# Patch-token mLSTM and Mamba layers with expert and routed feed-forward networks

A Trainium2 kernel in raw Bass, and a series of changes to it. Each change is traced through the code, then its result is given.

The kernel holds a batch of 4 sequences of 1104 padded columns in on-chip memory and runs an mLSTM layer with experts, then a Mamba layer and a routed feed-forward. In the Mamba part, `softplus` produces `dt` in three column groups of 368, and `split` breaks `dt` and `dt` times the input into three bf16-sized parts that the sync queue copies into `stack`. The scan then runs 12 segments of 16 steps: TensorE spreads input rows into PSUM banks 2 and 3 and step rows into banks 4 to 7, ScalarE takes the exponential in place, VectorE forms `bx` and scans into `hbuf`, GpSimd forms `hcbuf`, and TensorE sums the outputs in banks 0 and 1. The rings `hbuf`, `hcbuf` and `bx` have four slots each and lie in `work`, the memory that `softplus` uses through `soft`. Named semaphores with explicit counts order the engines.

## The inputs

The reference program's inputs, by name, type and shape:

~~~text
x: float32 [4, 64, 128, 64]
txt: float32 [4, 77, 64]
L0_tok_W: float32 [64, 1152]
L0_attn_Wq: float32 [64, 64]
L0_attn_bq: float32 [64]
L0_attn_Wk: float32 [64, 64]
L0_attn_bk: float32 [64]
L0_attn_Wv: float32 [64, 64]
L0_attn_bv: float32 [64]
L0_attn_Wg: float32 [64, 192]
L0_attn_bg: float32 [192]
L0_attn_input_bias: float32 [64]
L0_attn_norm_scale: float32 [64]
L0_ffn_Wr: float32 [64, 8]
L0_ffn_br: float32 [8]
L0_ffn_W1: float32 [8, 64, 64]
L0_ffn_b1: float32 [8, 64]
L0_ffn_g1: float32 [8, 64]
L0_ffn_be1: float32 [8, 64]
L0_ffn_m1: float32 [8, 64]
L0_ffn_v1: float32 [8, 64]
L0_ffn_W2: float32 [8, 64, 64]
L0_ffn_b2: float32 [8, 64]
L0_ffn_g2: float32 [8, 64]
L0_ffn_be2: float32 [8, 64]
L0_ffn_m2: float32 [8, 64]
L0_ffn_v2: float32 [8, 64]
L0_ffn_Wo: float32 [8, 64, 64]
L0_ffn_bo: float32 [8, 64]
L1_attn_W_in: float32 [256, 64]
L1_attn_conv_w: float32 [128, 4]
L1_attn_conv_b: float32 [128]
L1_attn_W_xproj: float32 [80, 128]
L1_attn_W_dt: float32 [128, 16]
L1_attn_b_dt: float32 [128]
L1_attn_A_log: float32 [128, 32]
L1_attn_D: float32 [128]
L1_attn_W_out: float32 [64, 128]
L1_attn_W_ff1: float32 [32, 64]
L1_attn_b_ff1: float32 [32]
L1_attn_W_ff2: float32 [64, 32]
L1_attn_b_ff2: float32 [64]
L1_ffn_attention_mask: float32 [8, 1, 1, 1024]
L1_ffn_wr: float32 [64, 1]
L1_ffn_br: float32 [1]
L1_ffn_w1: float32 [64, 256]
L1_ffn_b1: float32 [256]
L1_ffn_w2: float32 [256, 64]
L1_ffn_b2: float32 [64]
~~~

## The kernel

This version passes the check below. Parts that the changes do not touch are left out, as marked.

~~~python
import math
from contextlib import ExitStack
import numpy as np
import concourse.bass as bass
from concourse import mybir
F32 = mybir.dt.float32
BF16 = mybir.dt.bfloat16
ALU = mybir.AluOpType
ACT = mybir.ActivationFunctionType
AX_X = mybir.AxisListType.X
B, C, T, V = 4, 64, 128, 64
D = 64
PATCH, STRIDE, PAD = 16, 8, 8
NP_ = (T + PAD - PATCH) // STRIDE + 1
NF = PATCH // 2 + 1
assert PATCH == 2 * STRIDE and T == NP_ * STRIDE
RH = STRIDE // 2
TXT = 77
TOK = V * NP_
S = TOK + TXT
NPAIR = B // 2
L = 16
NC = -(-S // L)
SP = NC * L
NG = 3
G = SP // NG
CG = NC // NG
HC = 64 // L
E = 8
DI, DS, DTR, KC = 128, 32, 16, 4
NSEG = B * NG
NRING = 4
DB = 32
NQ = DB // (128 // DS)
NSTEP = DI // (128 // DS) // 2
NJ = DI // DB
HM = 32
HF = 256
KEEP = max(1, int(0.5 * S)) - 1
NT = -(-S // 128)
LAST = S - 128 * (NT - 1)
LASTP = SP - 128 * (NT - 1)
RMS_SCALE = 2.0 ** -30
EDGE = 2.0 ** -7
SQS = 3.0 ** -0.5
assert G <= 512 and NC % NG == 0 and SP == NG * G
OG = 7
NOG = -(-D // OG)
WEIGHTS = [("Wq", 128), ("Wk", 128), ("Wv", 128), ("Wi", 128), ("Wf", 128), ("Wo", 128), ("Wr", E), ("ebias", 128),
# ... lines 50 to 53 left out
EXPERTS = [("E1", E * 128), ("E2", E * 128), ("E3", E * 128)]
COLS = ["bq", "bk", "bv", "bi", "bf", "bo", "ib", "ns", "br", "conv_b", "b_dt", "Dm", "ff1b", "ff2b", "b1a", "b1b", "b_dt_low"]
BN = ["b1", "b2", "g1", "g2", "be1", "be2", "m1", "m2", "v1", "v2"]
def places(sizes):
    at, out = 0, {}
    for name, n in sizes:
        out[name] = (at, n)
        at += n
    return out, at
def build(nc, x, txt, wdft, wts, wexp, bn, out, dbg=None):
    lay, nw = places(WEIGHTS)
    elay, ne = places(EXPERTS)
    with ExitStack() as ctx:
        def sb(name, shape, dt=F32):
            return ctx.enter_context(nc.sbuf_tensor(name, shape, dt))
        sems = {}
        def s(name):
            if name not in sems:
                sems[name] = ctx.enter_context(nc.semaphore(name))
            return sems[name]
        PS = ctx.enter_context(nc.psum_tensor("PS", [128, 8, 512], F32))
        W_ = sb("weights", [128, nw])
        def w(name):
            a, n = lay[name]
            return W_[:, a:a + n]
        def col(name):
            a = lay["cols"][0] + COLS.index(name)
            return W_[:, a:a + 1]
        H = sb("hidden", [128, NPAIR, SP])
# ... lines 83 to 100 left out
        dram_decay = nc.dram_tensor("decay_rows", [NPAIR, 2, D * NC], F32, kind="Internal").ap()
# ... lines 102 to 108 left out
        WV = [P4, P8]
        ve, dfw, hr = P1, P5, P6
        DBC = big[:, 0:NPAIR * D * NC].rearrange("p (a n) -> p a n", a=NPAIR)
        UM = big[:, NPAIR * D * NC:].rearrange("p (a n) -> p a n", a=NPAIR)
# ... lines 113 to 120 left out
        INTER_BANKS = (4, 5, 0, 1, 2, 3)
        CB = 512 // (2 * L)
        IB = -(-(NC - 1) // CB)
        NL = NPAIR * L
        EW = big[:, 0:ne]
        def ew(name, e):
            a = elay[name][0] + e * 128
            return EW[:, a:a + 128]
        def twin(a, i):
            return a.rearrange("p a t -> p (a t)")[:, i * NPAIR * G:(i + 1) * NPAIR * G].rearrange("p (a t) -> p a t", a=NPAIR)
# ... lines 131 to 141 left out
        def batch_array(i, b):
            return big[:, (4 * i + b) * SP:(4 * i + b + 1) * SP]
        assert 16 * SP <= 2 * NPAIR * D * NC
        B4, C4 = (pool_[:, a:a + 2].rearrange("p s a t -> p (s a t)") for a in (1, 3))
        def b4(seg):
            return B4[:, (seg % B) * SP + (seg // B) * G:(seg % B) * SP + (seg // B + 1) * G]
        def c4(seg):
            return C4[:, (seg % B) * SP + (seg // B) * G:(seg % B) * SP + (seg // B + 1) * G]
        pick = Wt[0:3 * DB, 0:NQ * 64].bitcast(BF16)
        win_tap = Wt[:, NQ * 64:NQ * 64 + KC * DI]
        stack_own = sb("spread_rows", [128, 2, NJ * G])
        stack = [[a.rearrange("p (j t) -> p j t", j=NJ) for a in two]
                 for two in ((stack_own[:, 0], stack_own[:, 1]),
                             (P1.rearrange("p a t -> p (a t)")[:, 0:NJ * G], P10.rearrange("p a t -> p (a t)")[:, 0:NJ * G]))]
        rest = [[m.rearrange("p a t -> p (a t)")[:, (NJ + i) * G:(NJ + i + 1) * G] for i in range(2)] for m in (P1, P10)]
        def high(a):
            return a.bitcast(BF16).rearrange("p (t two) -> p t two", two=2)[:, :, 1]
        diagD = sb("D_diagonal", [128, 128])
        work = pool_[:, 5:9].rearrange("p s a t -> p (s a t)")
        dlo = [P10.rearrange("p a t -> p (a t)")[:, i * 2 * G:(i + 1) * 2 * G].rearrange("p (b t) -> p b t", b=2) for i in range(2)]
        def soft(i, k):
            a = (i * 2 + k % 2 if i < 2 else 2 + i) * B * G
            return work[:, a:a + B * G].rearrange("p (b t) -> p b t", b=B)
        def pair_of(i, p):
            return big[:, (4 * i + 2 * p) * SP:(4 * i + 2 * p + 2) * SP].rearrange("q (b t) -> q b t", b=2)
        def ring(i):
            n = 2 * NRING * G
            return [work[:, i * n:(i + 1) * n].rearrange("p (c h t) -> p c h t", c=NRING, h=2)[:, c] for c in range(NRING)]
        hbuf, hcbuf, bx = ring(0), ring(1), ring(2)
        carry = sb("scan_carry", [128, B * DS])
        STACKED = 16 * 2 * 3 * NJ
        def at(i, seg):
            a = (4 * i + seg % B) * SP + (seg // B) * G
            return big[:, a:a + G]
        def at_k(i, k):
            return big[:, 4 * i * SP:4 * (i + 1) * SP].rearrange("p (b t) -> p b t", b=B)[:, :, k * G:(k + 1) * G]
        TOK_BANKS = ((0, 1, 2), (3, 6, 7), (4, 5, 6), (7, 0, 1))
        wrow = [(P5, P6)[b // 2][:, b % 2] for b in range(B)]
        hid = [P7, P8, P9, P10]
        RES = big[:, 0:B * NT * D].rearrange("p (b j d) -> p b j d", b=B, j=NT)
        beats = [big[:, 4096 + i * 640:4096 + i * 640 + SP // 2].bitcast(BF16) for i in range(3)]
        later = Wt[:, 0:SP]
        ROWS = [(128, [(b, 4 * i + j) for j in range(4)]) for b in range(B) for i in range(2)] + \
               [(LAST, [(b, NT - 1) for b in range(B)])]
        RANK_BANKS = (3, 6)
        RESID = [(p, j, nj, n) for p in range(NPAIR) for j, nj, n in ((0, 4, 128), (4, 4, 128), (NT - 1, 1, LAST))]
        groups = [(p, k) for p in range(NPAIR) for k in range(NG)]
        NGR = len(groups)
        def cols(k):
            return slice(k * G, (k + 1) * G)
        def half(b):
            return slice(64 * (b % 2), 64 * (b % 2) + 64)
        def block_pieces(b, h):
            b0, b1, b2 = TOK_BANKS[b]
            return [(b0, 1, 0, 7), (b1, 0, 7, 8), (b2, 0, 15, 1)] if h else [(b0, 0, 0, 8), (b1, 0, 8, 8)]
        def chunks(a):
            return a.rearrange("p (c r) -> p c r", r=L)
        def stepper(eng, name):
            n = [0]
            def step(ins):
                n[0] += 1
                ins.then_inc(s(name), 1)
                eng.wait_ge(s(name), n[0])
            return step
        def seq_of(e):
            return e * 128, min(128, SP - e * 128)
        def ln_mean(pe, n, g):
            p, k = groups[g]
            if g >= 2:
                pe.wait_ge(s("ln_centred"), NGR * (n - 1) + g - 1)
            nc.tensor.matmul(PS[:, g % 2, 0:G], w("ones"), H[:, p, cols(k)], start=True, stop=True).then_inc(s("ln_mean"), 1)
        def ln_var(pe, n, g, sq):
            p, k = groups[g]
            pe.wait_ge(s("ln_sq"), NGR * (n - 1) + g + 1)
            if g >= 2:
                pe.wait_ge(s("ln_ln"), NGR * (n - 1) + g - 1)
            nc.tensor.matmul(PS[:, 2 + g % 2, 0:G], w("ones"), sq[:, p, cols(k)], start=True, stop=True).then_inc(s("ln_var"), 1)
        def ln_square(act, n, g, xc, sq):
            p, k = groups[g]
            act.wait_ge(s("ln_centred"), NGR * (n - 1) + g + 1)
            nc.scalar.activation(sq[:, p, cols(k)], xc[:, p, cols(k)], ACT.Square).then_inc(s("ln_sq"), 1)
        def ln_log(act, n, g, rs):
            p, k = groups[g]
            act.wait_ge(s("ln_var"), NGR * (n - 1) + g + 1)
            nc.scalar.activation(rs[:, p, cols(k)], PS[:, 2 + g % 2, 0:G], ACT.Ln, bias=EPS5, scale=1.0 / D).then_inc(s("ln_ln"), 1)
        def ln_root(act, n, gs, rs):
            act.wait_ge(s("ln_ln"), NGR * (n - 1) + gs[-1] + 1)
            for g in gs:
                p, k = groups[g]
                nc.scalar.activation(rs[:, p, cols(k)], rs[:, p, cols(k)], ACT.Exp, scale=-0.5).then_inc(s("ln_rs"), 1)
        def ln_centre(dve, n, g, xc):
            p, k = groups[g]
            dve.wait_ge(s("ln_mean"), NGR * (n - 1) + g + 1)
            nc.vector.scalar_tensor_tensor(xc[:, p, cols(k)], PS[:, g % 2, 0:G], -1.0 / D, H[:, p, cols(k)],
                                           ALU.mult, ALU.add).then_inc(s("ln_centred"), 1)
        def ln_scale(dve, n, g, xc, rs):
            p, k = groups[g]
            dve.wait_ge(s("ln_rs"), NGR * (n - 1) + g + 1)
            nc.vector.tensor_tensor(xc[:, p, cols(k)], xc[:, p, cols(k)], rs[:, p, cols(k)], ALU.mult).then_inc(s("ln_out"), 1)
        def ln_pe(pe, n, ready, sq):
            for g in range(NGR + 1):
                if g < NGR:
                    ready(g)
                    ln_mean(pe, n, g)
                if g >= 1:
                    ln_var(pe, n, g - 1, sq)
        def ln_act(act, n, xc, sq, rs):
            for g in range(NGR + 1):
                if g < NGR:
                    ln_square(act, n, g, xc, sq)
                if g >= 1:
                    ln_log(act, n, g - 1, rs)
            ln_root(act, n, range(NGR), rs)
        def ln_dve(dve, n, xc, rs):
            for g in range(NGR):
                ln_centre(dve, n, g, xc)
            for g in range(NGR):
                ln_scale(dve, n, g, xc, rs)
        block = ctx.enter_context(nc.Block())
        @block.sync
        def _(sp):
# ... lines 263 to 278 left out
            for p in range(NPAIR):
                for b2 in range(2):
                    sp.dma_start(DBC[64 * b2:64 * b2 + 64, p, :],
                                 dram_decay[p, b2:b2 + 1, :].to_broadcast([64, D * NC])).then_inc(s("decay_in"), 16)
            sp.wait_ge(s("states"), NPAIR)
            sp.dma_start(EW, wexp).then_inc(s("experts_in"), 16)
            for seg in range(NSEG):
                sp.wait_ge(s("rest_ready"), seg + 1)
                if seg == 1:
                    sp.wait_ge(s("xc_ps"), NPAIR * NG)
                    sp.wait_ge(s("z_ps"), NPAIR * NG)
                    sp.wait_ge(s("dt_ps"), NPAIR * NG)
                if seg >= 2:
                    sp.wait_ge(s("x_spread"), NSTEP * (seg - 1))
                    sp.wait_ge(s("dt_spread"), NSTEP * (seg - 1))
                for a in range(2):
                    for part, rows in enumerate((at(1 + a, seg), rest[a][0], rest[a][1])):
                        for j in range(NJ):
                            sp.dma_start(stack[seg % 2][a][DB * part:DB * part + DB, j],
                                         rows[DB * j:DB * j + DB]).then_inc(s(f"stack_in{seg % 2}"), 16)
            for x_, (n, members) in enumerate(ROWS):
                b, j = members[0]
# ... lines 301 to 308 left out
        def _(pe):
# ... lines 310 to 382 left out
            def turn(u):
                p, (t0, n) = u // NT, seq_of(u % NT)
                if u >= 2:
                    pe.wait_ge(s("rows_ev"), u - 1)
                nc.tensor.transpose(PS[0:n, 6 + u % 2, 0:128], ve[:, p, t0:t0 + n], w("ident"))
                nc.tensor.transpose(PS[0:n, 6 + u % 2, 128:256], k_[:, p, t0:t0 + n], w("ident")).then_inc(s("rows_ps"), 1)
            def chunks_of(x_):
                i = x_ % IB
                return range(1 + i * CB, min(1 + (i + 1) * CB, NC))
# ... lines 392 to 435 left out
            def ready2(g):
                pe.wait_ge(s("mlstm_out"), g + 1)
# ... lines 438 to 451 left out
            NX = NG * E
            def layer1(n):
                if n >= 1:
                    pe.wait_ge(s("h1_ev"), n)
                for p in range(NPAIR):
                    last = nc.tensor.matmul(PS[:, 2 + p, 0:G], ew("E1", n % E), P1[:, p, cols(n // E)],
                                            start=True, stop=True)
                last.then_inc(s("l1_ps"), 1)
# ... lines 460 to 467 left out
            def spread_weight(n):
                if n >= 2:
                    pe.wait_ge(s("hw_ready"), n - 1)
                nc.tensor.matmul(PS[:, 6 + n % 2, 0:G], pick8[:, (n % E) * 128:(n % E + 1) * 128], wTb[:, cols(n // E)],
                                 start=True, stop=True).then_inc(s("spread_w"), 1)
# ... lines 473 to 494 left out
            def ready3(g):
                pe.wait_ge(s("ffn_out"), g % NG + 1)
                if g == 0:
                    pe.wait_ge(s("ffn_out"), NG)
            ln_pe(pe, 3, ready3, P2)
            pe.wait_ge(s("win_ready"), 1)
            def in_proj(u):
# ... lines 502 to 508 left out
                for j in reversed(range(KC)):
                    back = KC - 1 - j
                    skip = back if k == 0 else 0
                    for b2 in range(2):
                        last = nc.tensor.matmul(PS[:, bank + b2, skip:G], win_tap[64 * b2:64 * b2 + 64, j * DI:(j + 1) * DI],
                                                P1[64 * b2:64 * b2 + 64, p, k * G + skip - back:(k + 1) * G - back],
                                                start=(back == 0), stop=(j == 0))
                last.then_inc(s("xc_ps"), 1)
                for b2 in range(2):
                    last = nc.tensor.matmul(PS[:, bank + 2 + b2, 0:G], w("Win")[64 * b2:64 * b2 + 64, DI:2 * DI],
                                            P1[64 * b2:64 * b2 + 64, p, cols(k)], start=True, stop=True)
                last.then_inc(s("z_ps"), 1)
            def u_of(u, b2):
                return batch_array(0, 2 * (u % NPAIR) + b2)[:, cols(u // NPAIR)]
            def low_rank(u):
                bank = 4 * (u % 2)
                pe.wait_ge(s("u_ready"), min(u + 5, NPAIR * NG))
                pe.wait_ge(s("z_ev"), min(u + 5, NPAIR * NG))
                if u >= 2:
                    pe.wait_ge(s("dt_abs"), u - 1)
# ... lines 529 to 536 left out
            def steps_of(u):
                bank = 4 * (u % 2)
                pe.wait_ge(s("dlo_ev"), u + 1)
                for b2 in range(2):
                    last = nc.tensor.matmul(PS[:, bank + b2, 0:G], w("WdtT"), dlo[u % 2][:, b2, :], start=True, stop=True)
                last.then_inc(s("dt_ps"), 1)
                pe.wait_ge(s("b_ev"), u + 1)
                for b2 in range(2):
                    last = nc.tensor.matmul(PS[:, bank + 2 + b2, 0:G], w("XC"), u_of(u, b2), start=True, stop=True)
# ... lines 546 to 548 left out
            for u in range(NPAIR * NG):
                low_rank(u)
                if u:
                    steps_of(u - 1)
            steps_of(NPAIR * NG - 1)
            pe.wait_ge(s("pick_ready"), 1)
            pe.wait_ge(s("dt_abs"), NPAIR * NG)
            pe.wait_ge(s("dt_relu"), NPAIR * NG)
            pe.wait_ge(s("c_ev"), NPAIR * NG)
            pe.wait_ge(s("diag_ready"), 1)
            def spread_input(t):
                seg, i = t // NSTEP, t % NSTEP
                if i == 0:
                    pe.wait_ge(s(f"stack_in{seg % 2}"), STACKED * (seg // 2 + 1))
                if t:
                    pe.wait_ge(s("b_used"), t)
                for h in range(2):
                    last = nc.tensor.matmul(PS[:, 2 + h, 0:G], pick[:, (i // 2) * 128:(i // 2 + 1) * 128],
                                            high(stack[seg % 2][1][0:3 * DB, 2 * (i % 2) + h]), start=True, stop=True)
                last.then_inc(s("x_spread"), 1)
            def spread_step(t):
                seg, i = t // NSTEP, t % NSTEP
                if t >= 2:
                    pe.wait_ge(s("scanned"), 2 * (t - 1))
                for h in range(2):
                    last = nc.tensor.matmul(PS[:, 4 + 2 * (t % 2) + h, 0:G], pick[:, (i // 2) * 128:(i // 2 + 1) * 128],
                                            high(stack[seg % 2][0][0:3 * DB, 2 * (i % 2) + h]), start=True, stop=True)
                last.then_inc(s("dt_spread"), 1)
            def start_y(seg):
                if seg >= 2:
                    pe.wait_ge(s("ys_ready"), seg - 1)
                nc.tensor.matmul(PS[:, seg % 2, 0:G], diagD[:, :], at(0, seg), start=True, stop=False,
                                 skip_group_check=True)
            def add_y(t):
                seg, i = t // NSTEP, t % NSTEP
                if i == 0:
                    start_y(seg)
                pe.wait_ge(s("hc_ready"), t + 1)
                for h in range(2):
                    r = DB * (2 * (i % 2) + h)
                    last = nc.tensor.matmul(PS[r:r + DB, seg % 2, 0:G], w("ysel")[:, (i // 2) * DB:(i // 2 + 1) * DB],
                                            hcbuf[t % NRING][:, h, :], start=False, stop=(i == NSTEP - 1 and h == 1),
                                            skip_group_check=True)
                last.then_inc(s("y_added"), 1)
            for t in range(NSEG * NSTEP):
                spread_input(t)
                spread_step(t)
                if t % 2 == 0 and t >= 4:
                    add_y(t - 4)
                    add_y(t - 3)
            for t in range(NSEG * NSTEP - 4, NSEG * NSTEP):
                add_y(t)
            pe.wait_ge(s("ys_ready"), NSEG)
            for g in range(NGR + 2):
                if g < NGR:
                    p, k = groups[g]
                    if g >= 2:
                        pe.wait_ge(s("mo_ev"), g - 1)
                    for b2 in range(2):
# ... lines 608 to 624 left out
            def ready4(g):
                pe.wait_ge(s("mamba_out"), g + 1)
            ln_pe(pe, 4, ready4, P2)
            pe.wait_ge(s("ln_out"), 4 * NGR)
            def weight_rows(b):
                for k in range(NG):
                    m = b * NG + k
                    if m >= 2:
                        pe.wait_ge(s("wrow_ev"), m - 1)
                    nc.tensor.matmul(PS[:, m % 2, 0:G], w("wr")[:, (b % 2) * 128:(b % 2 + 1) * 128], P1[:, b // 2, cols(k)],
                                     start=True, stop=True).then_inc(s("wrow_ps"), 1)
# ... lines 636 to 660 left out
            def hidden(b, y):
                m = b * 2 * NG + y
                if m >= 2:
                    pe.wait_ge(s("hid_ready"), m - 1)
                nc.tensor.matmul(PS[:, 4 + m % 2, 0:G], w("w1")[:, (b % 2) * HF + (y // NG) * 128:(b % 2) * HF + (y // NG + 1) * 128],
                                 P1[:, b // 2, cols(y % NG)], start=True, stop=True).then_inc(s("hid_ps"), 1)
# ... lines 667 to 708 left out
        def _(act):
            step = stepper(act, "act_step")
            def f(o, i, fn, **kw):
                return nc.scalar.activation(o, i, fn, **kw)
            def exp_ln_tables():
                nc.scalar.preload_act_table_set("natural_log_exp_and_others")
            exp_ln_tables()
            act.wait_ge(s("const_ready"), 1)
            def pad(b):
                act.wait_ge(s(f"x_in{b}"), 32)
                for hh in range(2):
                    ins = f(xs[half(hh), b, NP_], xs[64:128, b, NP_ - 1, RH - 1:RH, :].to_broadcast([64, RH, V]), ACT.Copy)
                ins.then_inc(s("x_pad"), 1)
            def shift_block(b):
                act.wait_ge(s("tok_ps"), b + 1)
                for bank, m, n, nm in block_pieces(b, 1 - b % 2):
                    ins = f(shifted[half(b), b // 2, n * V:(n + nm) * V], PS[half(1 - b), bank, m * V:(m + nm) * V], ACT.Copy)
                ins.then_inc(s("tok_shift"), 1)
            def gates(p):
                for k in range(NG):
# ... lines 729 to 779 left out
            for n in range(NL):
# ... lines 781 to 783 left out
                f(chunks(ve[:, p, :])[:, :, L - 1 - lag], chunks(WV[lag % 2][:, p, :])[:, :, L - 1],
                  ACT.Copy).then_inc(s("lag_ve"), 1)
            act.wait_ge(s("lag_sum"), NL - NPAIR)
            act.wait_ge(s("lag_ps"), NL)
            for u in range(NPAIR * NT + 1):
                if u < NPAIR * NT:
                    n = seq_of(u % NT)[1]
                    act.wait_ge(s("rows_ps"), u + 1)
                    if u >= 2:
                        act.wait_ge(s("spread_ready"), 2 * (u - 1))
                        act.wait_ge(s("khalf_ready"), u - 1)
                    f(rows_t[u % 2][0:n, :], PS[0:n, 6 + u % 2, 0:256], ACT.Copy).then_inc(s("rows_ev"), 1)
                if u >= 1:
                    p, j = (u - 1) // NT, (u - 1) % NT
                    ncs = seq_of(j)[1] // L
                    for b2 in range(2):
                        y = 2 * (u - 1) + b2
                        act.wait_ge(s("u_mm"), y + 1)
                        for hh in range(2):
                            nch = min(HC, ncs - hh * HC)
                            c0 = 8 * j + hh * HC
                            ins = f(UMc[half(b2), p, :, c0:c0 + nch],
                                    PS[half(hh), y % 4, 0:nch * D].rearrange("q (c i) -> q i c", i=D), ACT.Copy)
                        ins.then_inc(s("u_ev"), 1)
            for p in range(NPAIR):
                for i in range(IB):
                    c0, c1 = 1 + i * CB, min(1 + (i + 1) * CB, NC)
                    act.wait_ge(s("inter_ps"), p * IB + i + 1)
                    for b2 in range(2):
                        ins = f(WV[0][half(b2), p, c0 * L:c1 * L].rearrange("q (c r) -> q c r", r=L),
                                PS[0:64, INTER_BANKS[(p * IB + i) % 6], 0:(c1 - c0) * 2 * L].rearrange("q (c b r) -> q c b r", b=2, r=L)[:, :, b2],
                                ACT.Copy)
                    ins.then_inc(s("inter_moved"), 1)
            for p in range(NPAIR):
                act.wait_ge(s("gated"), p + 1)
# ... lines 819 to 830 left out
            def hidden1(n):
                act.wait_ge(s("l1_ps"), n + 1)
                if n >= 2:
                    act.wait_ge(s("l2_ps"), n - 1)
                e = n % E
                f(twin(h1b, n % 2), PS[:, 2:4, 0:G], ACT.Relu, bias=bnb[:, 0, e:e + 1],
                  scale=bns[:, 0, e:e + 1]).then_inc(s("h1_ev"), 1)
# ... lines 838 to 851 left out
            def pair_cols(i, u):
                return pair_of(i, u % NPAIR)[:, :, cols(u // NPAIR)]
            for u in range(NPAIR * NG):
                bank = 4 * (u % 2)
                act.wait_ge(s("xc_ps"), u + 1)
                f(pair_cols(0, u), PS[:, bank:bank + 2, 0:G], ACT.Silu, bias=col("conv_b")).then_inc(s("u_ready"), 1)
                act.wait_ge(s("z_ps"), u + 1)
                f(pair_cols(3, u), PS[:, bank + 2:bank + 4, 0:G], ACT.Silu).then_inc(s("z_ev"), 1)
            def left(u):
                bank = 4 * (u % 2)
                act.wait_ge(s("dlo_ps"), u + 1)
                if u >= 2:
                    act.wait_ge(s("dt_ps"), u - 1)
                f(dlo[u % 2], PS[:, bank:bank + 2, 0:G], ACT.Copy).then_inc(s("dlo_ev"), 1)
                act.wait_ge(s("b_ps"), u + 1)
                p, k = u % NPAIR, u // NPAIR
                f(B4[:, 2 * p * SP:2 * (p + 1) * SP].rearrange("q (b t) -> q b t", b=2)[:, :, cols(k)],
                  PS[:, bank + 2:bank + 4, 0:G], ACT.Copy).then_inc(s("b_ev"), 1)
            def magnitude(u):
                bank, p, k = 4 * (u % 2), u % NPAIR, u // NPAIR
                act.wait_ge(s("dt_ps"), u + 1)
                if k >= 2:
                    act.wait_ge(s("dt_series"), k - 1)
                f(soft(0, k)[:, 2 * p:2 * p + 2, :], PS[:, bank:bank + 2, 0:G], ACT.Abs, bias=col("b_dt")).then_inc(s("dt_abs"), 1)
# ... lines 876 to 882 left out
            def square(k):
                act.wait_ge(s("dt_low"), k + 1)
                act.wait_ge(s("dt_log"), k + 1)
                f(soft(0, k), soft(3, k), ACT.Square, bias=SQB, scale=SQS).then_inc(s("dt_square"), 1)
# ... lines 887 to 890 left out
                    magnitude(u - 1)
                    if u % 2 == 0:
                        logarithms(u // 2 - 1)
                        square(u // 2 - 1)
            def decay(t):
                seg, i = t // NSTEP, t % NSTEP
                act.wait_ge(s("dt_spread"), t + 1)
                for h in range(2):
                    g = (2 * (i % 2) + h) * NQ + i // 2
                    bank = 4 + 2 * (t % 2) + h
                    f(PS[:, bank, 0:G], PS[:, bank, 0:G], ACT.Exp, scale=aneg[:, g:g + 1]).then_inc(s("decay"), 1)
            act.wait_ge(s("a_ready"), 1)
            for t in range(NSEG * NSTEP):
                decay(t)
            for g in range(NGR + 2):
                if g < NGR:
                    p, k = groups[g]
                    act.wait_ge(s("mo_ps"), g + 1)
                    f(P1[:, p, cols(k)], PS[:, g % 2, 0:G], ACT.Copy).then_inc(s("mo_ev"), 1)
                if g >= 2:
                    p, k = groups[g - 2]
                    act.wait_ge(s("ff2_ps"), g - 1)
                    f(P4[:, p, cols(k)], PS[:, 4 + g % 2, 0:G], ACT.Sigmoid, bias=col("ff2b")).then_inc(s("ff2_ev"), 1)
            exp_ln_tables()
            ln_act(act, 4, P1, P2, P3)
            def weight_columns(b):
                act.wait_ge(s("wcol_ps"), b + 1)
                f(wcol[:, b, 0:NT - 1], PS[:, 2, b * NT:b * NT + NT - 1], ACT.Copy)
                f(wcol[0:LAST, b, NT - 1:NT], PS[0:LAST, 2, b * NT + NT - 1:b * NT + NT], ACT.Copy).then_inc(s("wcol_ev"), 1)
            for b in range(B):
                for k in range(NG):
# ... lines 922 to 927 left out
            def residual_part(i):
                pr, j0, nj, n = RESID[i]
                act.wait_ge(s("resid_ps"), i + 1)
                f(RES[0:n, 2 * pr:2 * pr + 2, j0:j0 + nj, :].rearrange("q b j d -> q j b d"),
                  PS[0:n, i % 2, 0:nj * 128].rearrange("q (j b d) -> q j b d", j=nj, b=2), ACT.Copy).then_inc(s("resid_ev"), 1)
            for b in range(B):
                for y in range(2 * NG):
                    m = b * 2 * NG + y
                    act.wait_ge(s("hid_ps"), m + 1)
                    f(hid[b][:, y // NG, cols(y % NG)], PS[:, 4 + m % 2, 0:G], ACT.Gelu_apprx_tanh,
                      bias=col("b1a" if y < NG else "b1b")).then_inc(s("hid_ready"), 1)
                    if b == 0 and y:
                        residual_part(y - 1)
# ... lines 941 to 943 left out
        def _(pool):
            step = stepper(pool, "pool_step")
            def forward_decays():
                pool.wait_ge(s("ik_ready"), 1)
                pool.wait_ge(s("iv_ready"), 1)
                pool.wait_ge(s("lag_prod"), NL // 2 + 1)
                fc, dc = (a.rearrange("p a (c r) -> p a c r", r=L) for a in (fs, dfw))
                step(nc.gpsimd.tensor_copy(dc[:, :, :, 0], fc[:, :, :, 0]))
                for r in range(1, L):
                    step(nc.gpsimd.tensor_tensor(dc[:, :, :, r], dc[:, :, :, r - 1], fc[:, :, :, r], ALU.mult))
                step(nc.gpsimd.tensor_copy(dend[:, :, :], dc[:, :, :, L - 1]))
                nc.gpsimd.memset(dend[:, :, 0:1], 0.0).then_inc(s("dend_ready"), 1)
                pool.wait_ge(s("dend_ready"), 1)
            pool.wait_ge(s("qkv_ev"), 3 * NGR)
            pool.wait_ge(s("tok_ps"), 4)
            for n in range(NL):
                lag, p = n // NPAIR, n % NPAIR
                if n >= 4:
                    pool.wait_ge(s("lag_ps"), n - 3)
                nc.gpsimd.tensor_tensor(prod[n % 4][:, 0:NC * (L - lag)].rearrange("p (c r) -> p c r", r=L - lag),
                                        chunks(q_[:, p, :])[:, :, lag:L], chunks(k_[:, p, :])[:, :, 0:L - lag],
                                        ALU.mult).then_inc(s("lag_prod"), 1)
                if n == 3:
                    pool.wait_ge(s("factors"), 2)
                    nc.gpsimd.tensor_tensor(v_, v_, li, ALU.mult).then_inc(s("iv_ready"), 1)
                if n == NL // 2:
                    forward_decays()
            pool.wait_ge(s("lag_read"), NL)
            pool.wait_ge(s("lag_ve"), NL)
            for p in range(NPAIR):
                step(nc.gpsimd.memset((P8, P10)[p], 0.0))
                for b2 in range(2):
                    ins = nc.gpsimd.tensor_copy(qdiag[p][half(b2), :, b2], chunks(q_[half(b2), p, :]))
                ins.then_inc(s("qdiag_ready"), 1)
                pool.wait_ge(s("qdiag_ready"), p + 1)
            pool.wait_ge(s("states"), NPAIR)
            nc.gpsimd.tensor_copy(pick8.rearrange("p (e m) -> p e m", e=E),
                                  w("eyes8").unsqueeze(2).to_broadcast([128, E, 128])).then_inc(s("experts_zero"), 1)
            pool.wait_ge(s("gated"), NPAIR)
            pool.wait_ge(s("experts_zero"), 1)
            nc.gpsimd.memset(P5, 0.0).then_inc(s("experts_zero"), 1)
            pool.wait_ge(s("u_mm"), 4 * NT)
            pool.wait_ge(s("experts_zero"), 2)
            nc.gpsimd.tensor_copy(pick.rearrange("p (e m) -> p e m", e=DB),
                                  w("eyes")[0:3 * DB].unsqueeze(2).to_broadcast([3 * DB, DB, DS])).then_inc(s("pick_ready"), 1)
            nc.gpsimd.tensor_tensor(win_tap.rearrange("p (j e) -> p j e", j=KC), w("cwrow").rearrange("p (j e) -> p j e", j=KC),
                                    w("Win")[:, 0:DI].unsqueeze(1).to_broadcast([128, KC, DI]), ALU.mult).then_inc(s("win_ready"), 1)
            pool.wait_ge(s("gateT"), 2)
            nc.gpsimd.tensor_copy(wT[0:32], wTb[0:32]).then_inc(s("bias_weights"), 1)
            def output_term(t):
                seg, i = t // NSTEP, t % NSTEP
                pool.wait_ge(s("scanned"), 2 * (t + 1))
                if seg // B < NG - 1:
                    a = (seg % B) * DS + 2 * i
                    nc.gpsimd.tensor_copy(carry[:, a:a + 2], hbuf[t % NRING][:, :, G - 1]).then_inc(s("carried"), 1)
                if t >= NRING:
                    pool.wait_ge(s("y_added"), t - NRING + 1)
                nc.gpsimd.tensor_tensor(hcbuf[t % NRING], hbuf[t % NRING], c4(seg).unsqueeze(1).to_broadcast([128, 2, G]),
                                        ALU.mult).then_inc(s("hc_ready"), 1)
            for t in range(NSEG * NSTEP):
                output_term(t)
            pool.wait_ge(s("x_spread"), NSTEP * NSEG)
            pool.wait_ge(s("dt_spread"), NSTEP * NSEG)
            nc.gpsimd.memset(later[:, 128:SP], 1.0)
            nc.gpsimd.tensor_copy(later[:, 0:128], w("after")).then_inc(s("later_ready"), 1)
            pool.wait_ge(s("ln_out"), 4 * NGR)
            nc.gpsimd.tensor_tensor(P4, H[:, :, :], P1, ALU.add).then_inc(s("residual"), 1)
        @block.vector
        def _(dve):
            step = stepper(dve, "dve_step")
            tt = nc.vector.tensor_tensor
            stt = nc.vector.scalar_tensor_tensor
            ts = nc.vector.tensor_scalar
            for c_, v in zip((EPS5, EPS8, ONE, HALF_LN, LN_EDGE, SQB),
# ... lines 1018 to 1030 left out
            def tokens_dve(b):
                dve.wait_ge(s("tok_shift"), b + 1)
                Hp = H[half(b), b // 2, 0:TOK].rearrange("q (v n) -> q n v", n=NP_)
                for bank, m, n, nm in block_pieces(b, b % 2):
                    ins = tt(Hp[:, n:n + nm], PS[half(b), bank, m * V:(m + nm) * V].rearrange("q (n v) -> q n v", v=V),
                             shifted[half(b), b // 2, n * V:(n + nm) * V].rearrange("q (n v) -> q n v", v=V), ALU.add)
                ins.then_inc(s("tokens"), 1)
            tokens_dve(0)
            dve.wait_ge(s("w_in"), 16)
# ... lines 1040 to 1075 left out
            step(tt(fs[:, :, 1:], lf[:, :, 1:], m_[:, :, 0:SP - 1], ALU.add))
            tt(fs, fs, m_, ALU.subtract).then_inc(s("exponents"), 1)
            tt(li, li, m_, ALU.subtract).then_inc(s("exponents"), 1)
            dve.wait_ge(s("factors"), 2)
            tt(ik, li, k_, ALU.mult).then_inc(s("ik_ready"), 1)
# ... lines 1081 to 1110 left out
            def state_scan(p):
                dve.wait_ge(s("decay_in"), 64)
                dve.wait_ge(s("u_ev"), 2 * NT * (p + 1))
                nc.vector.tensor_tensor_scan(UM[:, p, :], DBC[:, p, :], UM[:, p, :], 0.0, ALU.mult,
                                             ALU.add).then_inc(s("states"), 1)
            for u in range(NPAIR * NT):
# ... lines 1117 to 1120 left out
                tt(khalf[u % 2][0:n], rows_t[u % 2][0:n, 128:256].rearrange("q (b j) -> q b j", b=2).unsqueeze(2).to_broadcast([n, 2, 2, 64]),
                   w("hmask")[0:n].unsqueeze(1).unsqueeze(3).to_broadcast([n, 2, 2, 64]), ALU.mult).then_inc(s("khalf_ready"), 1)
                for b2 in range(2):
                    y = 2 * u + b2
# ... lines 1125 to 1127 left out
                    tt(spread[y % 4][0:n].rearrange("q (c i) -> q c i", i=D),
                       rows_t[u % 2][0:n, 64 * b2:64 * b2 + 64].unsqueeze(1).to_broadcast(shape),
                       w("cmask")[0:n].unsqueeze(2).to_broadcast(shape), ALU.mult).then_inc(s("spread_ready"), 1)
                if u == NT + 2:
                    state_scan(0)
# ... lines 1133 to 1160 left out
            step(nc.vector.tensor_reduce(gmax, lg, AX_X, ALU.max))
            tt(lg, lg, gmax.unsqueeze(2).to_broadcast(wide), ALU.subtract).then_inc(s("logits"), 1)
            dve.wait_ge(s("gate_exp"), 1)
            step(nc.vector.tensor_reduce(gsum, lg, AX_X, ALU.add))
# ... lines 1165 to 1195 left out
            def evacuate(u):
                bank, p, k = 4 * (u % 2), u % NPAIR, u // NPAIR
                dve.wait_ge(s("dt_ps"), u + 1)
                dve.wait_ge(s("dt_abs"), u + 1)
                if k >= 2:
                    dve.wait_ge(s("dt_large"), k - 1)
                ts(soft(1, k)[:, 2 * p:2 * p + 2, :], PS[:, bank:bank + 2, 0:G], col("b_dt_low"), -math.log1p(EDGE),
                   ALU.add, ALU.max).then_inc(s("dt_relu"), 1)
                dve.wait_ge(s("c_ps"), u + 1)
                nc.vector.tensor_copy(C4[:, 2 * p * SP:2 * (p + 1) * SP].rearrange("q (b t) -> q b t", b=2)[:, :, cols(k)],
                                      PS[:, bank + 2:bank + 4, 0:G]).then_inc(s("c_ev"), 1)
            def softplus(k):
                low, dt, large = soft(3, k), at_k(1, k), soft(2, k)
                dve.wait_ge(s("dt_exp"), k + 1)
                ts(low, soft(0, k), EDGE, None, ALU.min).then_inc(s("dt_low"), 1)
                dve.wait_ge(s("dt_log"), k + 1)
                dve.wait_ge(s("dt_relu"), NPAIR * (k + 1))
                stt(large, large, math.log1p(EDGE), soft(1, k), ALU.max, ALU.add).then_inc(s("dt_large"), 1)
                dve.wait_ge(s("dt_square"), k + 1)
                stt(dt, soft(0, k), 0.8125, low, ALU.add, ALU.mult).then_inc(s("dt_series"), 1)
                dve.wait_ge(s("dt_series"), k + 1)
                dve.wait_ge(s("dt_large"), k + 1)
                tt(dt, dt, large, ALU.add).then_inc(s("dt_sum"), 1)
                dve.wait_ge(s("dt_sum"), k + 1)
                tt(at_k(2, k), dt, at_k(0, k), ALU.mult).then_inc(s("dt_ready"), 1)
            step(ts(col("b_dt_low"), col("b_dt"), -math.log1p(EDGE), None, ALU.add))
            def split(seg):
                if seg % B == 0:
                    dve.wait_ge(s("dt_ready"), seg // B + 1)
                if seg:
                    dve.wait_ge(s(f"stack_in{(seg - 1) % 2}"), STACKED * ((seg - 1) // 2 + 1))
                else:
                    dve.wait_ge(s("xc_ps"), NPAIR * NG)
                    dve.wait_ge(s("z_ps"), NPAIR * NG)
                for a in range(2):
                    tt(rest[a][0], at(1 + a, seg), high(at(1 + a, seg)), ALU.subtract).then_inc(s("rest_mid"), 1)
                dve.wait_ge(s("rest_mid"), 2 * (seg + 1))
                for a in range(2):
                    ins = tt(rest[a][1], rest[a][0], high(rest[a][0]), ALU.subtract)
                ins.then_inc(s("rest_ready"), 1)
            for u in range(NPAIR * NG):
                evacuate(u)
                if u % 2:
                    softplus(u // 2)
                    if u == 1:
                        split(0)
            dve.wait_ge(s("dt_ready"), NG)
            dve.wait_ge(s("b_ev"), NPAIR * NG)
            def input_term(t):
                seg = t // NSTEP
                dve.wait_ge(s("x_spread"), t + 1)
                tt(bx[t % NRING], b4(seg).unsqueeze(1).to_broadcast([128, 2, G]), PS[:, 2:4, 0:G], ALU.mult).then_inc(s("b_used"), 1)
            def scan_half(t, h):
                seg, i = t // NSTEP, t % NSTEP
                b, k = seg % B, seg // B
                if h == 0:
                    dve.wait_ge(s("b_used"), t + 1)
                    if t >= NRING:
                        dve.wait_ge(s("hc_ready"), t - NRING + 1)
                    if k:
                        dve.wait_ge(s("carried"), t - B * NSTEP + 1)
                dve.wait_ge(s("decay"), 2 * t + h + 1)
                a = b * DS + 2 * i + h
                nc.vector.tensor_tensor_scan(hbuf[t % NRING][:, h, :], PS[:, 4 + 2 * (t % 2) + h, 0:G], bx[t % NRING][:, h, :],
                                             carry[:, a:a + 1] if k else 0.0, ALU.mult, ALU.add).then_inc(s("scanned"), 1)
            def finish_y(seg):
                dve.wait_ge(s("y_added"), NSTEP * (seg + 1))
                tt(at(3, seg), at(3, seg), PS[:, seg % 2, 0:G], ALU.mult).then_inc(s("ys_ready"), 1)
            for t in range(NSEG * NSTEP):
                if t:
                    scan_half(t - 1, 0)
                input_term(t)
                if t:
                    scan_half(t - 1, 1)
                if t % NSTEP == 2 and t // NSTEP < NSEG - 1:
                    split(t // NSTEP + 1)
                if t % NSTEP == 6 and t >= NSTEP:
                    finish_y(t // NSTEP - 1)
            for h in range(2):
                scan_half(NSEG * NSTEP - 1, h)
            finish_y(NSEG - 1)
            for g in range(NGR + 2):
                if 1 <= g <= NGR:
                    p, k = groups[g - 1]
                    dve.wait_ge(s("ff1_ps"), g)
                    ts(P2[:, p, cols(k)], PS[:, 2 + (g - 1) % 2, 0:G], col("ff1b"), None,
                       ALU.add).then_inc(s("ff1_ev"), 1)
                    dve.wait_ge(s("ff1_ev"), g)
# ... lines 1284 to 1342 left out
def pack(inputs):
    f = {k: np.asarray(v) for k, v in inputs.items()}
    z = np.float32
    def diag2(a):
        o = np.zeros((2 * a.shape[0], 2 * a.shape[1]), z)
        o[:a.shape[0], :a.shape[1]] = a
        o[a.shape[0]:, a.shape[1]:] = a
        return o
    def twice(a):
        return np.concatenate([a, a], 0)
    def rows(a):
        o = np.zeros((128, a.shape[1]), z)
        o[:a.shape[0]] = a
        return o
    def wide(a):
        return np.ascontiguousarray(rows(a.T).T)
    def column(v):
        return rows(v.reshape(-1, 1))
# ... lines 1361 to 1370 left out
    parts = {
        "Wq": diag2(f["L0_attn_Wq"]), "Wk": diag2(f["L0_attn_Wk"]), "Wv": diag2(f["L0_attn_Wv"]),
        "Wi": diag2(wg[:, 0:D]), "Wf": diag2(wg[:, D:2 * D]), "Wo": diag2(wg[:, 2 * D:]),
        "Wr": twice(f["L0_ffn_Wr"]), "ebias": rows(np.tile(f["L0_ffn_bo"], (3, 2))),
# ... lines 1375 to 1385 left out
        "b2row": np.tile(f["L1_ffn_b2"], (128, 1)), "brow": np.tile(f["L0_ffn_br"], (128, 1)),
        "A_log": f["L1_attn_A_log"].reshape(DI // 4, 4, DS).transpose(1, 2, 0).reshape(128, DI // 4),
        "cwrow": np.tile(f["L1_attn_conv_w"].T.reshape(1, KC * DI), (128, 1)),
        "ysel": (4 * np.arange(NQ)[None, :, None] + (idx // DS)[:, None, None] == np.arange(DB)[None, None, :]).astype(z).reshape(128, NQ * DB),
    }
    two = {"bq": f["L0_attn_bq"], "bk": f["L0_attn_bk"], "bv": f["L0_attn_bv"], "bi": bg[0:D], "bf": bg[D:2 * D],
           "bo": bg[2 * D:], "ib": f["L0_attn_input_bias"], "ns": f["L0_attn_norm_scale"],
           "ff1b": f["L1_attn_b_ff1"], "ff2b": f["L1_attn_b_ff2"], "br": np.tile(f["L1_ffn_br"], 64)}
# ... lines 1394 to 1409 left out
def kernel(**inputs):
# ... lines 1411 to 1414 left out
    args = {k: nc.dram_tensor(f"in_{k}", a.shape, mybir.dt.from_np(a.dtype), kind="ExternalInput").ap()
            for k, a in arrays.items()}
    out = nc.dram_tensor("out_h", (B, S, D), F32, kind="ExternalOutput").ap()
# ... lines 1418 to 1421 left out
~~~

## The check

Each version is built for the chip and then run in the instruction-level simulator with its race detector on. The run must end, and the outputs must be finite and agree with the reference within bounds. A version can fail by a data race (a PSUM bank conflict among them), a semaphore race, a deadlock, NaN or inf, wrong values, a read of memory that it has not written, or a refusal by the build. The simulator fills memory that was never written with NaN and refuses most reads of bytes that still belong to an earlier tile.

## Change 1, to the kernel above

~~~diff
--- before.py
+++ after.py
@@ -154,6 +154,14 @@
                  for two in ((stack_own[:, 0], stack_own[:, 1]),
                              (P1.rearrange("p a t -> p (a t)")[:, 0:NJ * G], P10.rearrange("p a t -> p (a t)")[:, 0:NJ * G]))]
         rest = [[m.rearrange("p a t -> p (a t)")[:, (NJ + i) * G:(NJ + i + 1) * G] for i in range(2)] for m in (P1, P10)]
+        moved = Wt[:, 1024:1024 + 2 * G].rearrange("p (h t) -> p h t", h=2)
+        order = (3, 0, 1, 2)
+        def shared(t):
+            return t % 4 == 3
+        def inputs_to(t):
+            return t - t % 4 + order.index(t % 4) + 1
+        def own_to(t):
+            return t + 1 - (t + 1) // 4
         def high(a):
             return a.bitcast(BF16).rearrange("p (t two) -> p t two", two=2)[:, :, 1]
         diagD = sb("D_diagonal", [128, 128])
@@ -169,6 +177,7 @@
             return [work[:, i * n:(i + 1) * n].rearrange("p (c h t) -> p c h t", c=NRING, h=2)[:, c] for c in range(NRING)]
         hbuf, hcbuf, bx = ring(0), ring(1), ring(2)
         carry = sb("scan_carry", [128, B * DS])
+        CARRIED = (NG - 1) * B * NSTEP
         STACKED = 16 * 2 * 3 * NJ
         def at(i, seg):
             a = (4 * i + seg % B) * SP + (seg // B) * G
@@ -558,10 +567,14 @@
             pe.wait_ge(s("diag_ready"), 1)
             def spread_input(t):
                 seg, i = t // NSTEP, t % NSTEP
-                if i == 0:
+                if i == 3:
                     pe.wait_ge(s(f"stack_in{seg % 2}"), STACKED * (seg // 2 + 1))
-                if t:
-                    pe.wait_ge(s("b_used"), t)
+                if t % 4 == 0:
+                    pe.wait_ge(s("x_moved"), t // 4 + 1)
+                elif t % 4 < 3:
+                    pe.wait_ge(s("b_used"), own_to(t - 1))
+                elif t > 3:
+                    pe.wait_ge(s("b_used"), own_to(t - 5))
                 for h in range(2):
                     last = nc.tensor.matmul(PS[:, 2 + h, 0:G], pick[:, (i // 2) * 128:(i // 2 + 1) * 128],
                                             high(stack[seg % 2][1][0:3 * DB, 2 * (i % 2) + h]), start=True, stop=True)
@@ -590,8 +603,12 @@
                                             hcbuf[t % NRING][:, h, :], start=False, stop=(i == NSTEP - 1 and h == 1),
                                             skip_group_check=True)
                 last.then_inc(s("y_added"), 1)
+            spread_input(3)
             for t in range(NSEG * NSTEP):
-                spread_input(t)
+                if not shared(t):
+                    spread_input(t)
+                elif t + 4 < NSEG * NSTEP:
+                    spread_input(t + 4)
                 spread_step(t)
                 if t % 2 == 0 and t >= 4:
                     add_y(t - 4)
@@ -900,8 +917,22 @@
                     bank = 4 + 2 * (t % 2) + h
                     f(PS[:, bank, 0:G], PS[:, bank, 0:G], ACT.Exp, scale=aneg[:, g:g + 1]).then_inc(s("decay"), 1)
             act.wait_ge(s("a_ready"), 1)
+            def move_input(t):
+                act.wait_ge(s("x_spread"), inputs_to(t))
+                if t >= 4:
+                    act.wait_ge(s("bx_ready"), t // 4)
+                f(moved, PS[:, 2:4, 0:G], ACT.Copy).then_inc(s("x_moved"), 1)
+            def carry_on(t):
+                b, i = t // NSTEP % B, t % NSTEP
+                act.wait_ge(s("scanned"), 2 * (t + 1))
+                f(carry[:, b * DS + 2 * i:b * DS + 2 * i + 2], hbuf[t % NRING][:, :, G - 1], ACT.Copy).then_inc(s("carried"), 1)
+            move_input(3)
             for t in range(NSEG * NSTEP):
+                if shared(t) and t + 4 < NSEG * NSTEP:
+                    move_input(t + 4)
                 decay(t)
+                if 1 <= t <= CARRIED:
+                    carry_on(t - 1)
             for g in range(NGR + 2):
                 if g < NGR:
                     p, k = groups[g]
@@ -993,14 +1024,19 @@
             def output_term(t):
                 seg, i = t // NSTEP, t % NSTEP
                 pool.wait_ge(s("scanned"), 2 * (t + 1))
-                if seg // B < NG - 1:
-                    a = (seg % B) * DS + 2 * i
-                    nc.gpsimd.tensor_copy(carry[:, a:a + 2], hbuf[t % NRING][:, :, G - 1]).then_inc(s("carried"), 1)
                 if t >= NRING:
                     pool.wait_ge(s("y_added"), t - NRING + 1)
                 nc.gpsimd.tensor_tensor(hcbuf[t % NRING], hbuf[t % NRING], c4(seg).unsqueeze(1).to_broadcast([128, 2, G]),
                                         ALU.mult).then_inc(s("hc_ready"), 1)
+            def input_term(t):
+                pool.wait_ge(s("x_moved"), t // 4 + 1)
+                if t >= NRING:
+                    pool.wait_ge(s("scanned"), 2 * (t - NRING + 1))
+                nc.gpsimd.tensor_tensor(bx[t % NRING], b4(t // NSTEP).unsqueeze(1).to_broadcast([128, 2, G]), moved,
+                                        ALU.mult).then_inc(s("bx_ready"), 1)
             for t in range(NSEG * NSTEP):
+                if t % 4 == 0:
+                    input_term(t + 3)
                 output_term(t)
             pool.wait_ge(s("x_spread"), NSTEP * NSEG)
             pool.wait_ge(s("dt_spread"), NSTEP * NSEG)
@@ -1243,17 +1279,19 @@
             dve.wait_ge(s("b_ev"), NPAIR * NG)
             def input_term(t):
                 seg = t // NSTEP
-                dve.wait_ge(s("x_spread"), t + 1)
+                dve.wait_ge(s("x_spread"), inputs_to(t))
                 tt(bx[t % NRING], b4(seg).unsqueeze(1).to_broadcast([128, 2, G]), PS[:, 2:4, 0:G], ALU.mult).then_inc(s("b_used"), 1)
             def scan_half(t, h):
                 seg, i = t // NSTEP, t % NSTEP
                 b, k = seg % B, seg // B
                 if h == 0:
-                    dve.wait_ge(s("b_used"), t + 1)
+                    if shared(t):
+                        dve.wait_ge(s("bx_ready"), t // 4 + 1)
+                    else:
+                        dve.wait_ge(s("b_used"), own_to(t))
                     if t >= NRING:
                         dve.wait_ge(s("hc_ready"), t - NRING + 1)
-                    if k:
-                        dve.wait_ge(s("carried"), t - B * NSTEP + 1)
+                        dve.wait_ge(s("carried"), min(t - NRING + 1, CARRIED))
                 dve.wait_ge(s("decay"), 2 * t + h + 1)
                 a = b * DS + 2 * i + h
                 nc.vector.tensor_tensor_scan(hbuf[t % NRING][:, h, :], PS[:, 4 + 2 * (t % 2) + h, 0:G], bx[t % NRING][:, h, :],
@@ -1264,7 +1302,8 @@
             for t in range(NSEG * NSTEP):
                 if t:
                     scan_half(t - 1, 0)
-                input_term(t)
+                if not shared(t):
+                    input_term(t)
                 if t:
                     scan_half(t - 1, 1)
                 if t % NSTEP == 2 and t // NSTEP < NSEG - 1:
~~~

Every fourth input product goes from the vector engine to GpSimd, which reads a ScalarE copy of the spread input in `moved`, and the `carry` copies go from GpSimd to ScalarE. Two things are to be checked: whether each write of PSUM banks 2 and 3 by `spread_input` follows the last read of their previous contents, and whether the first GpSimd write of `bx` follows `softplus`'s last read of `work`.

TensorE issues the spread inputs in the order 3, 0, 1, 2, 7, 4. Input 3 follows `c_ev` at 6, VectorE's last read of the C product. Input 0 waits for `x_moved` at 1, the ScalarE copy of input 3. Inputs 1, 2 and 7 wait for `b_used` at 1, 2 and 3, which are products 0, 1 and 2, and input 4 waits for `x_moved` at 2. Each write of banks 2 and 3 follows the read of its predecessor.

`softplus` keeps `low` in `soft(3, k)`, columns 7360 to 8831 of `work`; `bx[3]` is columns 8096 to 8831. GpSimd's `input_term(3)` waits only for `x_moved` at 1. Behind that stand `stack_in0`, fed by `split(0)` at `u == 1`, then `c_ev` at 6 from `evacuate(5)`, and ScalarE's `square(2)`, which waited for `dt_low` at 3. The chain ends at that third `dt_low`.

VectorE reads `low` once more, in the third `stt(dt, soft(0, k), 0.8125, low, ALU.add, ALU.mult)`, after `dt_square` at 3. Nothing before GpSimd's write waits for its `dt_series`, so the write and that read are unordered.

Verdict: it fails with a data race.

Result: the version failed with a data race.

~~~text
RaceCondition: Single-core race (core 0)
WRITE(pair_arrays) without proper synchronization with prior op READ(pair_arrays) which is DVE instruction #343, but this WRITE is only synchronized with DVE instructions through #341.
Prior Instruction I-7524 : DVE TensorScalarPtr wait:S[dt_square]>=3 out=[dt.float32@big_set+5152:[[17664, 128], [1104, 4], [1, 368]]] in=[dt.float32@pair_arrays_set+11040:[[22080, 128], [1, 1472]], 0.8125, dt.float32@pair_arrays_set+18400:[[22080, 128], [1, 1472]]] op0=AluOpType.add reverse0=False op1=AluOpType.mult reverse1=False apply_transpose=False is_tensor_scalar_addr=False is_scalar_tensor_tensor=True is_tensor_tensor_scan=False negate_second_output=False  update:S[dt_series]++1
[cut]
~~~

## Change 2, to the kernel above

~~~diff
--- before.py
+++ after.py
@@ -154,6 +154,14 @@
                  for two in ((stack_own[:, 0], stack_own[:, 1]),
                              (P1.rearrange("p a t -> p (a t)")[:, 0:NJ * G], P10.rearrange("p a t -> p (a t)")[:, 0:NJ * G]))]
         rest = [[m.rearrange("p a t -> p (a t)")[:, (NJ + i) * G:(NJ + i + 1) * G] for i in range(2)] for m in (P1, P10)]
+        moved = Wt[:, 1024:1024 + 2 * G].rearrange("p (h t) -> p h t", h=2)
+        order = (3, 0, 1, 2)
+        def shared(t):
+            return t % 4 == 3
+        def inputs_to(t):
+            return t - t % 4 + order.index(t % 4) + 1
+        def own_to(t):
+            return t + 1 - (t + 1) // 4
         def high(a):
             return a.bitcast(BF16).rearrange("p (t two) -> p t two", two=2)[:, :, 1]
         diagD = sb("D_diagonal", [128, 128])
@@ -169,6 +177,7 @@
             return [work[:, i * n:(i + 1) * n].rearrange("p (c h t) -> p c h t", c=NRING, h=2)[:, c] for c in range(NRING)]
         hbuf, hcbuf, bx = ring(0), ring(1), ring(2)
         carry = sb("scan_carry", [128, B * DS])
+        CARRIED = (NG - 1) * B * NSTEP
         STACKED = 16 * 2 * 3 * NJ
         def at(i, seg):
             a = (4 * i + seg % B) * SP + (seg // B) * G
@@ -558,10 +567,14 @@
             pe.wait_ge(s("diag_ready"), 1)
             def spread_input(t):
                 seg, i = t // NSTEP, t % NSTEP
-                if i == 0:
+                if i == 3:
                     pe.wait_ge(s(f"stack_in{seg % 2}"), STACKED * (seg // 2 + 1))
-                if t:
-                    pe.wait_ge(s("b_used"), t)
+                if t % 4 == 0:
+                    pe.wait_ge(s("x_moved"), t // 4 + 1)
+                elif t % 4 < 3:
+                    pe.wait_ge(s("b_used"), own_to(t - 1))
+                elif t > 3:
+                    pe.wait_ge(s("b_used"), own_to(t - 5))
                 for h in range(2):
                     last = nc.tensor.matmul(PS[:, 2 + h, 0:G], pick[:, (i // 2) * 128:(i // 2 + 1) * 128],
                                             high(stack[seg % 2][1][0:3 * DB, 2 * (i % 2) + h]), start=True, stop=True)
@@ -590,8 +603,12 @@
                                             hcbuf[t % NRING][:, h, :], start=False, stop=(i == NSTEP - 1 and h == 1),
                                             skip_group_check=True)
                 last.then_inc(s("y_added"), 1)
+            spread_input(3)
             for t in range(NSEG * NSTEP):
-                spread_input(t)
+                if not shared(t):
+                    spread_input(t)
+                elif t + 4 < NSEG * NSTEP:
+                    spread_input(t + 4)
                 spread_step(t)
                 if t % 2 == 0 and t >= 4:
                     add_y(t - 4)
@@ -900,8 +917,22 @@
                     bank = 4 + 2 * (t % 2) + h
                     f(PS[:, bank, 0:G], PS[:, bank, 0:G], ACT.Exp, scale=aneg[:, g:g + 1]).then_inc(s("decay"), 1)
             act.wait_ge(s("a_ready"), 1)
+            def move_input(t):
+                act.wait_ge(s("x_spread"), inputs_to(t))
+                if t >= 4:
+                    act.wait_ge(s("bx_ready"), t // 4)
+                f(moved, PS[:, 2:4, 0:G], ACT.Copy).then_inc(s("x_moved"), 1)
+            def carry_on(t):
+                b, i = t // NSTEP % B, t % NSTEP
+                act.wait_ge(s("scanned"), 2 * (t + 1))
+                f(carry[:, b * DS + 2 * i:b * DS + 2 * i + 2], hbuf[t % NRING][:, :, G - 1], ACT.Copy).then_inc(s("carried"), 1)
+            move_input(3)
             for t in range(NSEG * NSTEP):
+                if shared(t) and t + 4 < NSEG * NSTEP:
+                    move_input(t + 4)
                 decay(t)
+                if 1 <= t <= CARRIED:
+                    carry_on(t - 1)
             for g in range(NGR + 2):
                 if g < NGR:
                     p, k = groups[g]
@@ -993,14 +1024,21 @@
             def output_term(t):
                 seg, i = t // NSTEP, t % NSTEP
                 pool.wait_ge(s("scanned"), 2 * (t + 1))
-                if seg // B < NG - 1:
-                    a = (seg % B) * DS + 2 * i
-                    nc.gpsimd.tensor_copy(carry[:, a:a + 2], hbuf[t % NRING][:, :, G - 1]).then_inc(s("carried"), 1)
                 if t >= NRING:
                     pool.wait_ge(s("y_added"), t - NRING + 1)
                 nc.gpsimd.tensor_tensor(hcbuf[t % NRING], hbuf[t % NRING], c4(seg).unsqueeze(1).to_broadcast([128, 2, G]),
                                         ALU.mult).then_inc(s("hc_ready"), 1)
+            def input_term(t):
+                pool.wait_ge(s("x_moved"), t // 4 + 1)
+                if t >= NRING:
+                    pool.wait_ge(s("scanned"), 2 * (t - NRING + 1))
+                nc.gpsimd.tensor_tensor(bx[t % NRING], b4(t // NSTEP).unsqueeze(1).to_broadcast([128, 2, G]), moved,
+                                        ALU.mult).then_inc(s("bx_ready"), 1)
+            pool.wait_ge(s("dt_ready"), NG)
+            pool.wait_ge(s("b_ev"), NPAIR * NG)
             for t in range(NSEG * NSTEP):
+                if t % 4 == 0:
+                    input_term(t + 3)
                 output_term(t)
             pool.wait_ge(s("x_spread"), NSTEP * NSEG)
             pool.wait_ge(s("dt_spread"), NSTEP * NSEG)
@@ -1243,17 +1281,19 @@
             dve.wait_ge(s("b_ev"), NPAIR * NG)
             def input_term(t):
                 seg = t // NSTEP
-                dve.wait_ge(s("x_spread"), t + 1)
+                dve.wait_ge(s("x_spread"), inputs_to(t))
                 tt(bx[t % NRING], b4(seg).unsqueeze(1).to_broadcast([128, 2, G]), PS[:, 2:4, 0:G], ALU.mult).then_inc(s("b_used"), 1)
             def scan_half(t, h):
                 seg, i = t // NSTEP, t % NSTEP
                 b, k = seg % B, seg // B
                 if h == 0:
-                    dve.wait_ge(s("b_used"), t + 1)
+                    if shared(t):
+                        dve.wait_ge(s("bx_ready"), t // 4 + 1)
+                    else:
+                        dve.wait_ge(s("b_used"), own_to(t))
                     if t >= NRING:
                         dve.wait_ge(s("hc_ready"), t - NRING + 1)
-                    if k:
-                        dve.wait_ge(s("carried"), t - B * NSTEP + 1)
+                        dve.wait_ge(s("carried"), min(t - NRING + 1, CARRIED))
                 dve.wait_ge(s("decay"), 2 * t + h + 1)
                 a = b * DS + 2 * i + h
                 nc.vector.tensor_tensor_scan(hbuf[t % NRING][:, h, :], PS[:, 4 + 2 * (t % 2) + h, 0:G], bx[t % NRING][:, h, :],
@@ -1264,7 +1304,8 @@
             for t in range(NSEG * NSTEP):
                 if t:
                     scan_half(t - 1, 0)
-                input_term(t)
+                if not shared(t):
+                    input_term(t)
                 if t:
                     scan_half(t - 1, 1)
                 if t % NSTEP == 2 and t // NSTEP < NSEG - 1:
~~~

GpSimd takes every fourth input product, reading a ScalarE copy in `moved` after waits on `dt_ready` and `b_ev`, and ScalarE takes over the `carry` copies. Two things are to be checked: whether the first GpSimd write of `bx` follows every `softplus` access to the same bytes of `work`, and whether `carried` orders ScalarE's reads of `hbuf` and writes of `carry` against the scans.

`softplus` keeps `low` in `soft(3, k)`, columns 7360 to 8831 of `work`, and `bx[3]` is columns 8096 to 8831. GpSimd writes it first in `input_term(3)`, behind `pool.wait_ge(s("dt_ready"), NG)` with `NG` 3. The third `dt_ready` comes from a multiply that waits for `dt_sum` at 3; the sum waits for `dt_series` at 3, the series for `dt_square` at 3, and ScalarE's square for `dt_low` at 3. The write of `low` and both reads are therefore over. Later shared steps use slot 3 again and wait for `scanned` at `2 * (t - NRING + 1)`, the scan of step t - 4.

`carry_on(t)` runs for t from 0 to 127 after `scanned` at 2(t + 1), so it reads a finished `hbuf` slot. Scan t reuses that slot behind `carried` at min(t - 3, 128), which covers `carry_on(t - 4)`. From t = 64 scan t reads a `carry` column written by `carry_on(t - 64)`, needing t - 63; the wait supplies that up to t = 191, where both are 128. Overwriting a column in `carry_on(t)` follows scan t itself.

Verdict: it passes the check.

Result: the version passed the check.

## Change 3, on top of change 2

~~~diff
--- before.py
+++ after.py
@@ -155,7 +155,7 @@
                              (P1.rearrange("p a t -> p (a t)")[:, 0:NJ * G], P10.rearrange("p a t -> p (a t)")[:, 0:NJ * G]))]
         rest = [[m.rearrange("p a t -> p (a t)")[:, (NJ + i) * G:(NJ + i + 1) * G] for i in range(2)] for m in (P1, P10)]
         moved = Wt[:, 1024:1024 + 2 * G].rearrange("p (h t) -> p h t", h=2)
-        order = (3, 0, 1, 2)
+        order = (0, 3, 1, 2)
         def shared(t):
             return t % 4 == 3
         def inputs_to(t):
@@ -567,14 +567,16 @@
             pe.wait_ge(s("diag_ready"), 1)
             def spread_input(t):
                 seg, i = t // NSTEP, t % NSTEP
-                if i == 3:
+                if i == 0 and t % 4 == 0:
                     pe.wait_ge(s(f"stack_in{seg % 2}"), STACKED * (seg // 2 + 1))
-                if t % 4 == 0:
+                if t % 4 == 0 and t:
+                    pe.wait_ge(s("b_used"), own_to(t - 2))
+                elif t % 4 == 3:
+                    pe.wait_ge(s("b_used"), own_to(t - 3))
+                elif t % 4 == 1:
                     pe.wait_ge(s("x_moved"), t // 4 + 1)
-                elif t % 4 < 3:
+                elif t:
                     pe.wait_ge(s("b_used"), own_to(t - 1))
-                elif t > 3:
-                    pe.wait_ge(s("b_used"), own_to(t - 5))
                 for h in range(2):
                     last = nc.tensor.matmul(PS[:, 2 + h, 0:G], pick[:, (i // 2) * 128:(i // 2 + 1) * 128],
                                             high(stack[seg % 2][1][0:3 * DB, 2 * (i % 2) + h]), start=True, stop=True)
@@ -603,13 +605,15 @@
                                             hcbuf[t % NRING][:, h, :], start=False, stop=(i == NSTEP - 1 and h == 1),
                                             skip_group_check=True)
                 last.then_inc(s("y_added"), 1)
-            spread_input(3)
             for t in range(NSEG * NSTEP):
-                if not shared(t):
+                if t % 4 == 1:
+                    spread_input(t + 2)
+                    spread_step(t)
                     spread_input(t)
-                elif t + 4 < NSEG * NSTEP:
-                    spread_input(t + 4)
-                spread_step(t)
+                else:
+                    if not shared(t):
+                        spread_input(t)
+                    spread_step(t)
                 if t % 2 == 0 and t >= 4:
                     add_y(t - 4)
                     add_y(t - 3)
@@ -926,11 +930,10 @@
                 b, i = t // NSTEP % B, t % NSTEP
                 act.wait_ge(s("scanned"), 2 * (t + 1))
                 f(carry[:, b * DS + 2 * i:b * DS + 2 * i + 2], hbuf[t % NRING][:, :, G - 1], ACT.Copy).then_inc(s("carried"), 1)
-            move_input(3)
             for t in range(NSEG * NSTEP):
-                if shared(t) and t + 4 < NSEG * NSTEP:
-                    move_input(t + 4)
                 decay(t)
+                if t % 4 == 0:
+                    move_input(t + 3)
                 if 1 <= t <= CARRIED:
                     carry_on(t - 1)
             for g in range(NGR + 2):
@@ -1034,8 +1037,6 @@
                     pool.wait_ge(s("scanned"), 2 * (t - NRING + 1))
                 nc.gpsimd.tensor_tensor(bx[t % NRING], b4(t // NSTEP).unsqueeze(1).to_broadcast([128, 2, G]), moved,
                                         ALU.mult).then_inc(s("bx_ready"), 1)
-            pool.wait_ge(s("dt_ready"), NG)
-            pool.wait_ge(s("b_ev"), NPAIR * NG)
             for t in range(NSEG * NSTEP):
                 if t % 4 == 0:
                     input_term(t + 3)
~~~

The spread order in each group of four becomes 0, 3, 1, 2, with the waits and `move_input` calls rearranged to suit, and GpSimd's waits on `dt_ready` and `b_ev` before its loop are removed. Two things are to be checked: whether GpSimd's first `bx` write still follows `softplus` through `b_used`, `x_spread` and `x_moved`, and whether the new waits form no cycle among the engines.

TensorE issues `spread_input(3)` at t = 1, behind `b_used` at `own_to(0)`, which is 1. That count is VectorE's `input_term(0)`, which stands after `dve.wait_ge(s("dt_ready"), NG)`. The third `dt_ready` waits for `dt_sum` at 3, which waits for the last `dt_series`, the final read of `low` under `bx[3]`. `move_input(3)` waits for `x_spread` at 2, inputs 0 and 3, and GpSimd waits for its `x_moved`. The first `bx` write follows `softplus`.

Inputs 3, 1, 2, 4, 7 and 5 wait for `b_used` 1, `x_moved` 1, `b_used` 2, 3, 4 and `x_moved` 2, each the read of the input issued just before. `spread_step(1)` precedes `spread_input(1)`. `move_input(7)` follows `decay(4)` and needs `bx_ready` 1 and input 7. Ahead of input 7, `add_y(1)` needs `hc_ready` 2, hence scans 0 and 1. Product 4 sits between the halves of scan 3, which needs `decay(3)` and `bx_ready` 1, both earlier. `carry_on(3)` comes after the move, and the only count of `carried` that scan 4 needs is 1. Nothing the move needs lies behind it, and later groups repeat these offsets.

Verdict: it passes the check.

Result: the version passed the check.

## Change 4, to the kernel above

~~~diff
--- before.py
+++ after.py
@@ -1227,6 +1227,7 @@
                 else:
                     dve.wait_ge(s("xc_ps"), NPAIR * NG)
                     dve.wait_ge(s("z_ps"), NPAIR * NG)
+                    dve.wait_ge(s("dt_ps"), NPAIR * NG)
                 for a in range(2):
                     tt(rest[a][0], at(1 + a, seg), high(at(1 + a, seg)), ALU.subtract).then_inc(s("rest_mid"), 1)
                 dve.wait_ge(s("rest_mid"), 2 * (seg + 1))
@@ -1237,7 +1238,7 @@
                 evacuate(u)
                 if u % 2:
                     softplus(u // 2)
-                    if u == 1:
+                    if u == 5:
                         split(0)
             dve.wait_ge(s("dt_ready"), NG)
             dve.wait_ge(s("b_ev"), NPAIR * NG)
~~~

The call of `split(0)` moves from after the first `softplus` to after the last, and `split` gains a wait on `dt_ps` for segment 0. Two things are to be checked: whether `split(0)` writes `rest` only after the earlier readers of those bytes in `P1` and `P10` are done, and whether nothing that `split(0)` waits for depends on `rest_ready` or `stack_in0`.

`rest` occupies columns 1472 to 2207 of `P1` and of `P10`, from `(NJ + i) * G` with `NJ` 4 and `G` 368. TensorE reads `P1` in `in_proj`, and `split(0)` waits for `xc_ps` and `z_ps` at 6, the last of those matmuls; matmuls issued before them are also complete, since the Trainium skill's page "TensorE: Matmul & The Clock Gate" states that MATMULs complete in program order. In `P10`, `dlo` takes columns 0 to 1471, which do not meet `rest`. The writes of `rest` come after the readers.

`split(0)` waits for `dt_ready` at 1, which `softplus(0)` gave, and for `dt_ps` at 6, which `evacuate(5)` has already waited for on the same engine. TensorE signals that count in `steps_of(5)`, ahead of `spread_input(0)`, its first wait for `stack_in0`. The bank releases `dt_relu` and `c_ev` come from `evacuate(0)` to `evacuate(5)`, all issued before the call at `u == 5`. ScalarE's part of `softplus(2)` precedes its `decay` loop. In the printed lines `rest_ready` is awaited only by the sync queue's segment loop, so no wait of `split(0)` leads back to it.

Verdict: it passes the check.

Result: the version passed the check.
